# A change to a kernel

A Trainium2 kernel in raw Bass. Each change is traced through the code before it is run; then its result is given, and at the end why.

## The inputs

From the reference program:

~~~python
kernel_name = 'mk_decoder_preln_d2_seqx_r8_617a9c'
~~~

The reference program's inputs, by name, type and shape:

~~~text
x: float32 [8, 256, 128]
ctx_1024: float32 [8, 256, 128]
mask_SxS2_ik0: int32 [256, 256]
L0_attn_A_real: float32 [128]
L0_attn_A_imag: float32 [128]
L0_attn_B: float32 [128, 128]
L0_attn_C: float32 [128, 128]
L0_xattn_Wq: float32 [128, 128]
L0_xattn_bq: float32 [128]
L0_xattn_Wk: float32 [128, 128]
L0_xattn_bk: float32 [128]
L0_xattn_Wv: float32 [128, 128]
L0_xattn_bv: float32 [128]
L0_xattn_Wo: float32 [128, 128]
L0_xattn_bo: float32 [128]
L0_ffn_Wg: float32 [128, 128]
L0_ffn_bg: float32 [128]
L0_ffn_We: float32 [8, 128, 128]
L0_ffn_be: float32 [8, 128]
L1_attn_bv_q: float32 [128]
L1_attn_bv_k: float32 [128]
L1_attn_bv_v: float32 [128]
L1_xattn_Wq: float32 [128, 128]
L1_xattn_bq: float32 [128]
L1_xattn_Wk: float32 [128, 128]
L1_xattn_bk: float32 [128]
L1_xattn_Wv: float32 [128, 128]
L1_xattn_bv: float32 [128]
L1_xattn_Wo: float32 [128, 128]
L1_xattn_bo: float32 [128]
L1_ffn_Wg: float32 [8, 128]
L1_ffn_W1: float32 [8, 256, 128]
L1_ffn_W2: float32 [8, 128, 256]
L1_ffn_W3: float32 [8, 256, 128]
~~~

## The kernel

This version passes the check below. Parts that the changes do not touch are left out, as marked.

~~~python
from contextlib import ExitStack
import concourse.bass as bass
from concourse import mybir
ALU = mybir.AluOpType
ACT = mybir.ActivationFunctionType
AX = mybir.AxisListType
F32 = mybir.dt.float32
BF16 = mybir.dt.bfloat16
I32 = mybir.dt.int32
P = 128
B, S, D = 8, 256, 128
NT = B * S // P
H, HD = 16, 8
E = 8
HID = 256
CAP = B * S // E
# ... lines 17 to 23 left out
SLOT = 16
SLOTS = 2 * B
NTILE = SLOT * SLOTS
LEAD = 24
AT = dict(
# ... lines 29 to 35 left out
    ff_norm=33, ff_apply=35, ff_turn=38, ff_copy=38, ff_logit=41, ff_lcopy=40, ff_max=42, ff_exp=43, ff_hot=43,
    ff_inv=45, ff_hturn=44, ff_hcopy=44, ff_hstore=48, ff_hload=52, ff_mask0=53, ff_mask1=57, ff_mask2=61, ff_mask3=63,
    ff_expert0=64, ff_expert1=64, ff_relu=65, ff_add=64, ff_stats=66,
# ... lines 39 to 45 stand in the diff
            ff_turn=(0, 0), ff_logit=(2, 1), ff_hturn=(2, 0), ff_expert=(0, 1),
            sg_turn=(2, 0), sg_score=(1, None), sg_out=(1, 1), mask=(2, None))
FIRST, END = -60, NTILE + 40
NSSM, NQ, NFF, NSG, NQ1, NMOE = range(6)
NORMS = 6
EARLY = dict(ssm=(0, 8, 4), ctx=(0, 8, 4), k=(0, 5, 4), q=(0, 8, 4))
def due(step, first, count):
    i, left = divmod(step - first, SLOT)
# ... lines 54 to 60 left out
def decoder(nc, a, out):
    ctx = ExitStack()
    with ctx:
        def sb(name, shape, dt=F32):
            return ctx.enter_context(nc.sbuf_tensor(name, shape, dt))
        def sem(name):
            return ctx.enter_context(nc.semaphore(name))
# ... lines 68 to 71 left out
        score_ps = [bank(f"score_ps{i}") for i in range(2)]
        st_ps = [bank(f"st_ps{i}") for i in range(2)]
        pv_ps = bank("pv_ps")
        work_ps = [bank(f"work_ps{i}") for i in range(3)]
        lane_ps, o_ps, t_ps = work_ps[0:2], pv_ps, work_ps[2]
        quad_ps = [o_ps, t_ps]
# ... lines 78 to 91 stand in the diff
        blockf = sb("blockf", [P, P])
        emask = sb("emask", [P, E])
# ... lines 94 to 103 left out
        CQ, CK, CAR, CAI, CSQ, CSK, CV = 0, 2, 4, 5, 6, 7, 8
        sgn = sb("sgn", [P, 4])
        svb = sb("svb", [P, P])
        wg_pad = sb("wg_pad", [P, 248])
# ... lines 108 to 113 left out
        t1, t2 = sb("t1", [P, S]), sb("t2", [P, S])
# ... lines 115 to 117 left out
        z6 = sb("z6", [P, NT, D])
# ... lines 119 to 133 left out
        kraw, qraw = ring("kraw", 2, [P, S]), ring("qraw", 2, [P, S])
# ... lines 135 to 177 left out
        zT6 = oT_all[:, :, :].rearrange("p a (b n) -> p (a b) n", n=P)
        xgT = z_all[:, :, :].rearrange("p a (b n) -> p (a b) n", n=P)
        xg = probs_all[:, 16:24, :].rearrange("p a (b n) -> p (a b) n", n=P)
# ... lines 181 to 200 stand in the diff
        nm8 = sb("nm8", [P, E])
        rs8 = sb("rs8", [P, E])
# ... lines 203 to 205 left out
        def dram(name, shape, dt):
            return nc.dram_tensor(name, shape, dt, kind="Internal").ap()
# ... lines 208 to 214 stand in the diff
        pool_const, pool_step, pool_late = sem("pool_const"), sem("pool_step"), sem("pool_late")
        act_setup, setup_ps, setup_act = sem("act_setup"), sem("setup_ps"), sem("setup_act")
# ... lines 217 to 223 left out
        z_ready = [sem(f"z_ready{i}") for i in range(NORMS)]
# ... lines 225 to 236 left out
        s_psum, s_maxed = sem("s_psum"), sem("s_maxed")
        m_split, mT_psum, m_copied = sem("m_split"), sem("mT_psum"), sem("m_copied")
        m_neg, emx_ready, em_ready = sem("m_neg"), sem("emx_ready"), sem("em_ready")
        st_psum, exp_done = sem("st_psum"), sem("exp_done")
# ... lines 241 to 248 left out
        tanh_done, aw_ready = sem("tanh_done"), sem("aw_ready")
        rows_out = sem("rows_out")
# ... lines 251 to 261 stand in the diff
        up_psum, tanh1_done, hT_ready = sem("up_psum"), sem("tanh1_done"), sem("hT_ready")
        down_psum, y_ready = sem("down_psum"), sem("y_ready")
# ... lines 264 to 272 left out
        SCORE_AT = tuple((pair, qt) for pair in range(8) for qt in range(2))
        def spot(item):
            i, half_ = SPOT[item]
# ... lines 276 to 287 left out
        turn_moe = []
        for src, dst in ((w1n, w1T), (w3n, w3T)):
            turn_moe += [([src[:, i, :] for i in range(4 * j, 4 * j + 4)], dst[:, 4 * j:4 * j + 4, :]) for j in range(4)]
        turn_moe += [([w2n[:, 2 * j + i // 2, P * (i % 2):P * (i % 2) + P] for i in range(4)],
# ... lines 292 to 299 stand in the diff
            return a[n].rearrange("(n o) -> n o", o=1)
        N_SMALL = 13
        @block.sync
        def _(sp):
# ... lines 304 to 315 left out
            sp.dma_start(x_all[:, 2:NT, :], a["x"][1:B].rearrange("b (t p) d -> p (b t) d", p=P)).then_inc(ld_x, 16)
# ... lines 317 to 325 left out
            def store_parts(src_parts, scr, plan, stored):
                slot = 0
                for run in plan:
                    n = len(run)
                    src = src_parts[:, run[0]:run[0] + 1, :].to_broadcast([P, n, S]) if run[0] == run[-1] else \
                        src_parts[:, 0:n, :]
                    sp.dma_start(scr[slot:slot + n].rearrange("s p n -> p s n"), src).then_inc(stored, 16)
# ... lines 333 to 368 left out
            for step in range(FIRST, END):
# ... lines 370 to 390 left out
                if step == AT["moe_load"]:
# ... lines 392 to 394 left out
                    sp.dma_start(w1n[:, :, :], a["L1_ffn_W1"].rearrange("e (t p) c -> p (e t) c", p=P)).then_inc(ld_moe, 16)
                    sp.dma_start(w3n[:, :, :], a["L1_ffn_W3"].rearrange("e (t p) c -> p (e t) c", p=P)).then_inc(ld_moe, 16)
                    sp.dma_start(w2n[:, :, :], a["L1_ffn_W2"].rearrange("e c h -> c e h")).then_inc(ld_moe, 16)
# ... lines 398 to 408 stand in the diff
        def _(pool):
            n = [0]
            def step_(ins):
                n[0] += 1
                ins.then_inc(pool_step, 1)
                pool.wait_ge(pool_step, n[0])
            ts, tt = pool.tensor_scalar, pool.tensor_tensor
            step_(pool.memset(ident[:, :], 0.0))
            step_(pool.affine_select(out=ident[:, :], in_=ident[:, :], compare_op=ALU.not_equal, fill=1.0,
                                     base=0, pattern=[[-1, P]], channel_multiplier=1))
# ... lines 419 to 421 left out
            pool.memset(wg_pad[:, :], 0.0).then_inc(pool_const, 1)
# ... lines 423 to 438 left out
            pool.memset(stk_f[96:128, 0:24 * P], 1.0 + 0x3F80 / float(2 ** 23)).then_inc(pool_const, 1)
            pool.wait_ge(pool_const, 3)
            def constants():
                pool.iota(iota_rev[:, :], pattern=[[-1, P]], base=P, channel_multiplier=0,
                          allow_small_or_imprecise_dtypes=True)
                step_(pool.memset(halfmask[:, :], 0.5))
                for c in (0, 256):
                    ins = pool.affine_select(out=halfmask[:, c:c + P], in_=halfmask[:, c:c + P], compare_op=ALU.is_ge,
                                             fill=0.0, base=0, pattern=[[1, P]], channel_multiplier=-1)
# ... lines 448 to 460 stand in the diff
                                             base=-E * i, pattern=[[-1, E]], channel_multiplier=1))
                step_(pool.tensor_copy(below[:, :].rearrange("p (c e) -> p c e", e=E),
                                       emask[:, :].unsqueeze(1).to_broadcast([P, NT, E])))
                pool.tensor_copy(blockf[:, :], below[:, :])
                step_(pool.tensor_copy(blockb[:, :], below[:, :]))
                pool.affine_select(out=below[:, :].rearrange("p (c e) -> p c e", e=E),
                                   in_=below[:, :].rearrange("p (c e) -> p c e", e=E), compare_op=ALU.is_gt,
                                   fill=0.0, base=0, pattern=[[E, NT], [0, E]], channel_multiplier=-1
# ... lines 469 to 475 left out
            def decayed(b):
                pool.wait_ge(scan_done, b + 1)
                tt(ha[b % 2][:, 0, :], ga[b % 2][:, 0, :], t1[:, :], ALU.mult)
                tt(ha[b % 2][:, 1, :], ga[b % 2][:, 1, :], t2[:, :], ALU.mult).then_inc(h_ready, 1)
            def split(src, parts, done):
# ... lines 481 to 483 left out
                tt(parts[:, 2, :], rest[:, :], parts[:, 1, :], ALU.subtract).then_inc(done, 1)
# ... lines 485 to 492 left out
            def split_max(k):
                pool.wait_ge(s_maxed, SLOT * (k + 1))
# ... lines 495 to 502 left out
                tt(part(2), rest_, part(1), ALU.subtract).then_inc(m_split, 1)
            def masked_part(b):
# ... lines 505 to 507 left out
                tt(em[b % 2][:, :, :, :], mvx[b % 2][:, :, :, :],
                   emx[b % 2][:, :, :].unsqueeze(3).to_broadcast([P, 2, H, 9]), ALU.mult).then_inc(em_ready, 1)
            def add_experts(b):
                pool.wait_ge(relu_done, b + 1)
                tt(xs(b), xs(b), ytmp[b % 2][:, :, :], ALU.add).then_inc(x_ready[NFF], 1)
            def sign_norm(b):
# ... lines 514 to 521 left out
                ins.then_inc(z_ready[NSG], 1)
                pool.wait_ge(z_ready[NSG], b + 1)
# ... lines 524 to 557 left out
            def gather(u):
                pool.indirect_dma_start(out=xg[:, u, :], out_offset=None, in_=zrows[:, :],
                                        in_offset=bass.IndirectOffsetOnAxis(ap=ids[:, u:u + 1], axis=0)
                                        ).then_inc(gathered[u if u < 2 else u // 2 + 1], 16)
            def scatter(u):
                pool.wait_ge(y_ready, u + 1)
                wait(pool, scattered, 32 * (u // 2))
                pool.indirect_dma_start(out=out.rearrange("b s d -> (b s) d"),
                                        out_offset=bass.IndirectOffsetOnAxis(ap=ids[:, u:u + 1], axis=0),
# ... lines 567 to 577 stand in the diff
                scatter(2 * e)
                scatter(2 * e + 1)
# ... lines 580 to 583 left out
        def _(act):
            def copy(o, i):
                return act.activation(o, i, ACT.Copy)
# ... lines 587 to 594 left out
            def turned(i):
                act.wait_ge(setup_ps, i + 1)
                n = len(turn[i][0]) * P
                src, dst = banks[i][:, 0:n].rearrange("p (k n) -> p k n", n=P), turn[i][1]
                if i == 1:
                    src = src.rearrange("p k (h d) -> p k h d", d=HD)
                    dst = dst.rearrange("p k (d h) -> p k h d", d=HD)
                copy(dst, src).then_inc(setup_act, 1)
# ... lines 603 to 607 left out
            act.activation(svs, svrow, ACT.Sign).then_inc(act_setup, 1)
            turned(2)
            def norm_apply(i, b, o):
# ... lines 611 to 614 left out
                ins.then_inc(z_ready[i], 1)
            def z_turned(i, b, o, ps):
                act.wait_ge(zT_psum[i], b + 1)
                copy(o, ps).then_inc(zT_ready[i], 1)
            def context_turned(b):
                act.wait_ge(ctxT_psum, b + 1)
                copy(ctxT[:, b, :], spot("ctx_turn")).then_inc(ctxT_ready, 1)
            def keys(k):
                act.wait_ge(kv_psum, k + 1)
                wait(act, k_split, k - 1)
                act.activation(kraw[k % 2][:, :], spot("kv_mm")[:, 0:S], ACT.Identity,
                               bias=cols[:, CK + k // B:CK + k // B + 1]).then_inc(k_raw, 1)
# ... lines 627 to 629 left out
            def masked_values(b):
                act.wait_ge(mv_psum, b + 1)
                wait(act, em_ready, b - 1)
                copy(mvx[b % 2][:, :, :, :], spot("mv_mm")[:, 0:2 * H * 9]).then_inc(mv_ready, 1)
            def queries(k):
                act.wait_ge(q_psum, k + 1)
                wait(act, q_split, k - 1)
                act.activation(qraw[k % 2][:, :], spot("q_mm"), ACT.Identity,
                               bias=cols[:, CQ + k // B:CQ + k // B + 1]).then_inc(q_raw, 1)
            def maxima_turned(k):
# ... lines 640 to 642 left out
                copy(mT[k % 2][:, :], spot("max_turn")[0:48, :]).then_inc(m_copied, 1)
# ... lines 644 to 646 left out
            def exps(n):
# ... lines 648 to 650 left out
                act.activation(probs[n % 12][:, :, :], st_ps[n % 2][:, :], ACT.Exp, scale=SCALE).then_inc(exp_done, 1)
            def evacuate(n):
                act.wait_ge(pv_done, 2 * n + 2)
                copy(oT_all[:, n % 8, :], pv_ps[:, 0:S]).then_inc(o_evac, 1)
            def attention_turned(k):
# ... lines 656 to 658 left out
                copy(attT[k % 2][:, :], spot("att_turn")).then_inc(attT_ready, 1)
            def logits(b):
                act.wait_ge(lg_psum, b + 1)
                wait(act, hot_ready, b - 1)
                copy(lexp[b % 2][:, :, :], spot("ff_logit")).then_inc(lg_copied, 1)
            def logit_exps(b):
                act.wait_ge(lg_max, b + 1)
                wait(act, lg_exp, b)
                for t in range(2):
                    ins = act.activation(ejunk[:, t, :], lexp[b % 2][:, t, :], ACT.Exp,
                                         bias=lmax[b % 2][:, 2 + t:3 + t], accum_out=lmax[b % 2][:, 4 + t:5 + t])
                ins.then_inc(lg_exp, 1)
            def hot_turned(b):
# ... lines 672 to 675 left out
                copy(hotTb[b % 2][:, :], spot("ff_hturn")[0:E, :]).then_inc(hotT_ready, 1)
# ... lines 677 to 684 left out
            def signs(b):
                act.wait_ge(zT_psum[NSG], b + 1)
                wait(act, sg_psum, b - 1)
                act.activation(kb[b % 2][:, :], spot("sg_turn"), ACT.Sign)
                act.activation(qb[b % 2][:, :], spot("sg_turn"), ACT.Sign, scale=sgn[:, 2:3]).then_inc(zT_ready[NSG], 1)
            def tanhs(b):
                act.wait_ge(sg_psum, b + 1)
# ... lines 692 to 697 stand in the diff
                if 0 <= step < NTILE:
                    exps(step)
# ... lines 700 to 746 left out
                for b in due(step, AT["sg_sign"], B):
                    signs(b)
                for b in due(step, AT["sg_tanh"], B):
# ... lines 750 to 763 stand in the diff
                act.wait_ge(xgT_psum, u + 1)
                copy(xgT[:, u, :], lane_ps[u % 2][:, 0:P]).then_inc(xgT_ready, 1)
            def gated(u):
# ... lines 767 to 769 left out
                act.activation(act1[u % 2], score_ps[u % 2][:, 0:S], ACT.Tanh, scale=0.5).then_inc(tanh1_done, 1)
# ... lines 771 to 778 left out
        def _(pe):
            mm = nc.tensor.matmul
            tr = nc.tensor.transpose
# ... lines 782 to 806 left out
            def z_turn(i, b, z, item):
                pe.wait_ge(z_ready[i], b + 1)
# ... lines 809 to 812 left out
            def drive(b):
                pe.wait_ge(zT_ready[NSSM], b + 1)
                ps = take("ssm_drive", wa_ready, b + 1)
                mm(ps[:, :], wT[:, SB, :], zT_ssm[b % 2], start=True, stop=True).then_inc(w_psum, 1)
# ... lines 817 to 849 left out
            def queries(k):
# ... lines 851 to 853 left out
                mm(ps[:, :], wT[:, WQ + l, :], zT_q[k % 2], start=True, stop=True).then_inc(q_psum, 1)
            def score_tile(n):
# ... lines 856 to 858 left out
                wait(pe, s_maxed, n - 1)
                pair, qt = SCORE_AT[u]
# ... lines 861 to 871 left out
            def st_bias(n):
                wait(pe, exp_done, n - 1)
                mm(st_ps[n % 2][:, :], identb[:, :], mbias[:, n % 2, :].unsqueeze(1).to_broadcast([P, 2, S]),
                   start=True, stop=False)
            def st_tile(n):
# ... lines 877 to 881 left out
                if not masked:
                    wait(pe, exp_done, n - 1)
# ... lines 884 to 888 left out
            def values(n):
                k, q = divmod(n, NQUAD)
                o, i = divmod(q, 2)
                pe.wait_ge(exp_done, 4 * n + 4)
# ... lines 893 to 943 left out
            def hot_turn(b):
                pe.wait_ge(hot_ready, b + 1)
                ps = take("ff_hturn", hotT_ready, b + 1)
                for t in range(2):
                    ins = tr(ps[0:E, P * t:P * t + P], hot[b % 2][:, t, :], ident[:, :])
                ins.then_inc(hotT_psum, 1)
            def experts(b, t):
                ps = take("ff_expert", relu_done, b + 1) if t == 0 else spot("ff_expert")
                y = ps[:, P * t:P * t + P]
                mm(y, hotT[b % 2][:, P * t:P * t + P], b_exp[:, :], start=True, stop=False)
# ... lines 954 to 959 stand in the diff
                mm(ps[:, 0:S], kb[b % 2][:, 0:P], qb[b % 2][:, :], start=True, stop=True)
                mm(ps[:, S:S + P], kb[b % 2][:, P:S], qb[b % 2][:, P:S], start=True, stop=True).then_inc(sg_psum, 1)
            def sign_out(b):
# ... lines 963 to 965 left out
                mm(ps[:, 0:P], w[:, 0:P], v[:, 0, :], start=True, stop=True)
                mm(ps[:, P:2 * P], w[:, P:S], v[:, 0, :], start=True, stop=False)
                mm(ps[:, P:2 * P], w[:, S:384], v[:, 1, :], start=False, stop=True).then_inc(y_psum[NSG], 1)
            for step in range(FIRST, END):
# ... lines 970 to 1018 left out
                    z_turn(NSG, b, z_sg[b % 2], "sg_turn")
                for b in due(step, AT["sg_score"], B):
# ... lines 1021 to 1053 stand in the diff
            pe.wait_ge(pick_ready, 4)
            mm(t_ps[:, 152:153], below[:, :], cum[:, P - 1:P], start=True, stop=True)
            mm(t_ps[:, 160:160 + E], ones[:, :], g[:, 24:24 + E], start=True, stop=True).then_inc(pick_psum, 1)
# ... lines 1057 to 1068 stand in the diff
                    pe.wait_ge(y_ready, u - 1)
                for t in range(2):
                    ins = mm(quad_ps[u % 2][:, 0:P], hT[u % 2][:, t, :], w2T[:, 2 * (u // 2) + t, :],
                             start=(t == 0), stop=(t == 1))
                ins.then_inc(down_psum, 1)
            pe.wait_ge(moe_wT, len(turn_moe))
            def turn_in(u):
# ... lines 1076 to 1081 left out
                tr(lane_ps[u % 2][:, 0:P], xg[:, u, :], ident[:, :]).then_inc(xgT_psum, 1)
# ... lines 1083 to 1102 left out
        def _(dve):
            n = [0]
            def link(ins):
                n[0] += 1
                ins.then_inc(dve_chain, 1)
                dve.wait_ge(dve_chain, n[0])
            ts, tt, stt = dve.tensor_scalar, dve.tensor_tensor, dve.scalar_tensor_tensor
# ... lines 1110 to 1137 left out
            tt(v[M2], v[T1_], v[Z0], ALU.add).then_inc(tab_sq, 1)
# ... lines 1139 to 1169 left out
            def small_weights():
# ... lines 1171 to 1182 left out
                tt(row_parts[:, 2, :, :], row_rest, row_parts[:, 1, :, :], ALU.subtract).then_inc(rows_split, 1)
# ... lines 1184 to 1186 left out
            def mask_bias():
# ... lines 1188 to 1190 left out
                ts(mbias[:, :, :], turned, -1.0, -BIG, ALU.add, ALU.mult).then_inc(mbias_ready, 1)
# ... lines 1192 to 1201 left out
            def residual(i, b, ps):
                dve.wait_ge(y_psum[i], b + 1)
                tt(xs(b), xs(b), ps.rearrange("p (t d) -> p t d", t=2), ALU.add).then_inc(x_ready[i], 1)
# ... lines 1205 to 1207 left out
            def maximum(m):
                k, u = divmod(m, SLOT)
                pair, qt = SCORE_AT[u]
# ... lines 1211 to 1214 left out
                if k < B:
                    dve.tensor_reduce(mx[k % 2][:, qt, 2 * pair:2 * pair + 2], s2, AX.X, ALU.max).then_inc(s_maxed, 1)
                else:
# ... lines 1218 to 1221 left out
                    ins.then_inc(s_maxed, 1)
            def masked_max(b):
                k = B + b
                dve.wait_ge(s_maxed, SLOT * (k + 1))
                wait(dve, em_ready, b - 1)
                ts(emx[b % 2][:, :, :], mx[k % 2][:, :, :], -SCALE, -1.0e-9, ALU.mult, ALU.min).then_inc(m_neg, 1)
            def normalise(k):
# ... lines 1229 to 1239 left out
                tt(a4, t4[:, :, :, 0:HD], r4.unsqueeze(3).to_broadcast([P, 16, 2, HD]), ALU.mult).then_inc(norm_done, 1)
# ... lines 1241 to 1250 left out
            def one_hot(b):
# ... lines 1252 to 1255 left out
                dve.tensor_reduce(hot[b % 2][:, :, :], lhit[:, :, :].rearrange("p t (g e) -> p t e g", e=E),
                                  AX.X, ALU.max).then_inc(hot_ready, 1)
# ... lines 1258 to 1267 left out
            for step in range(FIRST, END):
# ... lines 1269 to 1311 left out
                for b in due(step, AT["sg_add"], B):
                    residual(NSG, b, spot("sg_out"))
# ... lines 1314 to 1357 stand in the diff
            link(dve.tensor_copy(g[:, 5:6], t_ps[:, 148:149]))
            link(ts(cum[:, :], cum[:, :], g[:, 5:6], g[:, 4:5], ALU.add, ALU.is_le))
            link(tt(eq[:, :], eq[:, :], cum[:, :], ALU.mult))
            link(tt(sel[:, :], sel[:, :], eq[:, :], ALU.add))
            dve.wait_ge(gate_exp, 1)
            dve.tensor_tensor_scan(cum[:, :], ones[:, :], sel[:, :], 0.0, ALU.mult, ALU.add)
            link(dve.tensor_tensor_reduce(eq[:, :], ex[:, :], sel[:, :], 1.0, 0.0, ALU.mult, ALU.add, g[:, 22:23]))
            ts(g[:, 24:24 + E], emask[:, :], g[:, 22:23], None, ALU.mult).then_inc(pick_ready, 1)
            dve.wait_ge(pick_psum, 5)
            dve.reciprocal(rs8[:, :], t_ps[:, 160:160 + E])
            link(dve.tensor_copy(g[:, 6:7], t_ps[:, 152:153]))
            link(stt(pos[:, :], cum[:, :], g[:, 6:7], sel[:, :], ALU.add, ALU.mult))
            ts(pos[:, :], pos[:, :], -1.0, None, ALU.add).then_inc(pick_ready, 1)
            dve.wait_ge(pick_psum, 6)
            link(dve.tensor_copy(slot_i[:, :], t_ps[:, 256:384]))
            ts(high_i[:, :], slot_i[:, :], 4, None, ALU.arith_shift_right)
# ... lines 1374 to 1390 stand in the diff
                dve.wait_ge(wslot_ready, u + 1)
                if e >= 2:
# ... lines 1393 to 1395 left out
            for u in range(UNITS):
                dve.wait_ge(ws_psum, u + 1)
                ts(wlog[:, u:u + 1], lane_ps[u % 2][:, S:S + 1], nm8[:, u // 2:u // 2 + 1], None,
                   ALU.add).then_inc(ws_added, 1)
# ... lines 1400 to 1429 left out
~~~

## The check

Each version is built for the chip and then run in the instruction-level simulator with its race detector on. The run must end, and the outputs must be finite and agree with the reference within bounds. A version can fail by a data race, a semaphore race, a deadlock, NaN or inf, wrong values, a read of memory that it has not written, or a refusal by the build. The simulator fills memory that was never written with NaN and refuses most reads of bytes that still belong to an earlier tile. The race detector takes semaphore waits and drains, with what follows from them, as order. Queue order serves between TensorE's matmuls and transposes, except in the row-tile case below; on another engine it does not order a compute instruction's write after an earlier compute instruction's read, whatever the distance. It also counts as data races, when nothing orders them, two engines on one PSUM bank and 32-partition quadrant, reads included; two matmuls from different row tiles of one tiling mode into one bank and quadrant; and two Pool instructions in which different Q7 cores both read or both write the same 16 partitions, the cores being counted from each operand's start partition. A wait on an engine's compute instruction covers its earlier compute instructions. Most reads of SBUF or PSUM bytes last written under another tensor's name are refused, padding included.

## Change 1, to the kernel above

~~~diff
--- before.py
+++ after.py
@@ -39,7 +39,9 @@
     sg_norm=66, sg_turn=74, sg_sign=74, sg_score=76, sg_tanh=77, sg_weight=77, sg_out=83, sg_add=83, sg_stats=85,
     moe_norm=158, moe_apply=165,
     small_read=-52, rows_store=-30, mask_bits=26, mask_turn=32, mask_bias=35,
-    constants=-20, constants_moe=206, moe_load=216,
+    constants=-20, constants_moe=246, moe_load=216,
+    gate_turn0=262, gate_turn1=263, gate_turn2=267, gate_turn3=268,
+    gate_copy0=263, gate_copy1=264, gate_copy2=268, gate_copy3=269,
 )
 SPOT = dict(q_turn=(1, 0), q_mm=(0, 0), max_turn=(0, 0), out_turn=(2, None), att_turn=(0, 0), att_proj=(0, 1),
             ssm_turn=(0, 0), ssm_drive=(1, 0), ssm_read=(1, 1), ctx_turn=(1, 0), kv_mm=(1, None), mv_mm=(0, None),
@@ -78,14 +80,17 @@
         banks = score_ps + st_ps
         def turn_bank(i):
             return (lane_ps + score_ps)[i % 4]
+        GATE = ((range(0, 4), score_ps[0]), (range(4, 8), score_ps[1]), (range(8, 12), st_ps[0]),
+                (range(12, 14), st_ps[1]), (range(14, 16), score_ps[0]))
         ident = sb("ident", [P, P])
         identb = sb("identb", [P, P], BF16)
         ones = sb("ones", [P, P])
         iota_rev = sb("iota_rev", [P, P])
-        iota16 = sb("iota16", [P, 16])
         tokp = sb("tokp", [P, 2])
-        tilec = sb("tilec", [P, NT])
-        digits = sb("digits", [P, 3], I32)
+        tilen = sb("tilen", [P, P])
+        tileb = sb("tileb", [P, P], BF16)
+        signed, room, first = sb("signed", [P, 6]), sb("room", [P, 6]), sb("first", [P, 6])
+        stride, offset = sb("stride", [P, 6, 6]), sb("offset", [P, 6, 6])
         halfmask = sb("halfmask", [P, 384])
         blockb = sb("blockb", [P, P], BF16)
         below = sb("below", [P, P])
@@ -181,20 +186,23 @@
         sc, ex, eq, cum = er[:, 0:P], er[:, P:S], ei[:, 0:P], ei[:, P:S]
         sel, pos = t1[:, 0:P], t1[:, P:S]
         g = sb("g", [P, 64])
-        uthr = sb("uthr", [P, 12], I32)
-        V, DB, F, NF = uthr[:, 0:1], uthr[:, 1:2], uthr[:, 2:5], uthr[:, 5:8]
-        shifted = sb("shifted", [P, 16, 3], I32)
-        cntb = sb("cntb", [P, 4], BF16)
-        cand = [eq, cum, sel]
+        found, tried, base = sb("found", [P, 1]), sb("tried", [P, 6]), sb("base", [P, 6])
+        cntb = sb("cntb", [P, 6], BF16)
+        cand = [eq, cum, sel, pos]
+        upper, lower = kraw[0][:, 0:P], kraw[0][:, P:S]
+        whole, parts_i = kraw[1][:, 0:P], kraw[1][:, P:S].bitcast(I32)
+        key_i, scandj = qraw[0][:, 0:P].bitcast(I32), [qraw[1][:, 0:P], qraw[1][:, P:S]]
         m8 = zT_all[0:1, 7, :]
         probs_b = probs_all[:, :, :].rearrange("p a n -> p (a n)").bitcast(BF16)
-        hot_high = probs_b[:, 0:P * 16].rearrange("p (n k) -> p n k", k=16)
-        hot_low = probs_b[:, P * 16:2 * P * 16].rearrange("p (n k) -> p n k", k=16)
-        place = probs_b[:, 2 * P * 16:4 * P * 16].rearrange("p (v n k) -> p v n k", v=2, k=16)
+        hot_high = probs_b[:, 0:P * 16].rearrange("p (k n) -> p k n", k=16)
+        hot_low = probs_b[:, P * 16:2 * P * 16].rearrange("p (k n) -> p k n", k=16)
+        place = probs_b[:, 2 * P * 16:4 * P * 16].rearrange("p (v k n) -> p v k n", v=2, k=16)
         slot_i, high_i = ei[:, 0:P].bitcast(I32), t2[:, P:S].bitcast(I32)
-        high_f, low_f = t2[:, 0:P], t1[:, P:S]
-        idpair = sb("idpair", [16, 32 * E])
-        idrows = sb("idrows", [16, E, 16], I32)
+        high_f, low_f = (v_.bitcast(BF16)[:, 0:P] for v_ in (t2[:, 0:P], t1[:, P:S]))
+        idpair = sb("idpair", [P, 2, 16, E], BF16)
+        spread = sb("spread", [P, 2, P], BF16)
+        lowmask = sb("lowmask", [P, 16])
+        idspread, idsum = sb("idspread", [P, 4, 16, E]), sb("idsum", [P, 2, 2, E])
         ids = sb("ids", [P, 2 * E], I32)
         wslot = sb("wslot", [P, 2 * E])
         wlog = sb("wlog", [P, 2 * E])
@@ -208,7 +216,6 @@
         kscr = [dram(f"kscr{i}", (SPLITS, P, S), BF16) for i in range(3)]
         qscr = [dram(f"qscr{i}", (SPLITS, P, S), BF16) for i in range(3)]
         hotscr = [dram(f"hotscr{i}", (E, S), BF16) for i in range(2)]
-        idscr = dram("idscr", (E, CAP), I32)
         zrows = dram("zrows", (B * S, D), F32)
         ld_tab, ld_x0, ld_ssm, ld_qk, ld_vo = sem("ld_tab"), sem("ld_x0"), sem("ld_ssm"), sem("ld_qk"), sem("ld_vo")
         ld_small, ld_x, ld_ff, ld_moe = sem("ld_small"), sem("ld_x"), sem("ld_ff"), sem("ld_moe")
@@ -251,11 +258,11 @@
         zT6_psum, zT6_ready = sem("zT6_psum"), sem("zT6_ready")
         pick_ready, pick_psum = sem("pick_ready"), sem("pick_psum")
         nm_ready, gate_exp = sem("nm_ready"), sem("gate_exp")
-        cnt_ready, tot_psum = sem("cnt_ready"), sem("tot_psum")
+        try_ready, cnt_ready, sign_ready, tot_psum = sem("try_ready"), sem("cnt_ready"), sem("sign_ready"), sem("tot_psum")
         moe_turned, moe_wT = sem("moe_turned"), sem("moe_wT")
         hot_low_ready = sem("hot_low_ready")
-        hot_tiles, id_psum, idrows_ready = sem("hot_tiles"), sem("id_psum"), sem("idrows_ready")
-        ids_stored, ids_ready = sem("ids_stored"), sem("ids_ready")
+        hot_tiles, id_psum, idpair_ready = sem("hot_tiles"), sem("id_psum"), sem("idpair_ready")
+        idspread_psum, ids_ready = sem("idspread_psum"), sem("ids_ready")
         ws_added = sem("ws_added")
         gathered = [sem(f"gathered{i}") for i in range(E + 1)]
         xgT_psum, xgT_ready, ws_psum, wslot_ready = sem("xgT_psum"), sem("xgT_ready"), sem("ws_psum"), sem("wslot_ready")
@@ -292,8 +299,11 @@
                       w2T[:, 4 * j:4 * j + 4, :]) for j in range(4)]
         UNITS = 2 * E
         AHEAD = 7
-        TP = 9
-        DIGITS = [(b, 2) for b in range(29, 0, -2)] + [(0, 1)]
+        TP = 4
+        STRIDES = [7 ** i for i in range(5, -1, -1)]
+        SIGNS = (1.0, 1.0, 1.0, 1.0, -1.0, -1.0)
+        NTRY, NVEC = len(SIGNS), 4
+        NSTEP = 2 * len(STRIDES)
         def row_of(n):
             return a[n].rearrange("(o n) -> o n", o=1)
         def col_of(n):
@@ -398,11 +408,6 @@
             sp.wait_ge(z_ready[NMOE], B)
             sp.dma_start(zrows.rearrange("(t p) d -> p t d", p=P), z6[:, :, :]).then_inc(rows_out, 16)
             sp.dma_start(out.rearrange("b (t p) d -> p (b t) d", p=P), x_all[:, :, :]).then_inc(rows_out, 16)
-            sp.wait_ge(idrows_ready, 1)
-            sp.dma_start(idscr.rearrange("e (h l) -> h e l", l=16), idrows[:, :, :]).then_inc(ids_stored, 16)
-            sp.wait_ge(ids_stored, 16)
-            sp.dma_start(ids[:, :].rearrange("p (e i) -> p e i", i=2), idscr.rearrange("e (p i) -> p e i", i=2)
-                         ).then_inc(ids_ready, 16)
             sp.wait_ge(rows_out, 32)
             sp.wait_ge(scattered, 16 * UNITS)
         @block.gpsimd
@@ -448,13 +453,26 @@
                 ins.then_inc(pool_late, 1)
                 pool.wait_ge(pool_late, 1)
             def constants_moe():
-                pool.iota(iota16[:, :], pattern=[[1, 16]], base=0, channel_multiplier=0,
-                          allow_small_or_imprecise_dtypes=True)
                 pool.iota(tokp[:, :], pattern=[[0, 2]], base=0, channel_multiplier=1,
                           allow_small_or_imprecise_dtypes=True)
-                pool.iota(tilec[:, :], pattern=[[1, NT]], base=0, channel_multiplier=0,
-                          allow_small_or_imprecise_dtypes=True)
-                pool.iota(digits[:, :], pattern=[[1, 3]], base=1, channel_multiplier=0)
+                step_(pool.iota(tilen[:, :].rearrange("p (c e) -> p c e", e=E), pattern=[[1, NT], [0, E]], base=0,
+                                channel_multiplier=0, allow_small_or_imprecise_dtypes=True))
+                pool.tensor_copy(tileb[:, :], tilen[:, :])
+                step_(pool.memset(spread[:, :, :], 1.0))
+                v_ = spread[:, :, :].rearrange("p u (g l) -> p u g l", l=16)
+                step_(pool.affine_select(out=v_, in_=v_, compare_op=ALU.is_ge, fill=0.0, base=0,
+                                         pattern=[[-64, 2], [-8, 8], [0, 16]], channel_multiplier=1))
+                step_(pool.affine_select(out=v_, in_=v_, compare_op=ALU.is_ge, fill=0.0, base=7,
+                                         pattern=[[64, 2], [8, 8], [0, 16]], channel_multiplier=-1))
+                for j, sign_ in enumerate(SIGNS):
+                    pool.memset(room[:, j:j + 1], CAP - 0.5 if sign_ > 0 else 2 * CAP - B * S - 1.0)
+                    pool.memset(signed[:, j:j + 1], sign_)
+                    for i, d in enumerate(STRIDES):
+                        off = (j + 1) * d if sign_ > 0 else 0.5 - (j + 1) * d
+                        pool.memset(offset[:, i, j:j + 1], off)
+                        pool.memset(stride[:, i, j:j + 1], sign_ * d)
+                        if i == 0:
+                            pool.memset(first[:, j:j + 1], off - sign_ * 2.0 ** 15)
                 step_(pool.memset(emask[:, :], 0.0))
                 for i in range(NT):
                     step_(pool.affine_select(out=emask[:, :], in_=emask[:, :], compare_op=ALU.not_equal, fill=1.0,
@@ -567,11 +585,10 @@
                                         in_=ysc[u // 2 % 2][:, u % 2, :], in_offset=None, compute_op=ALU.add,
                                         ).then_inc(scattered, 16)
             pool.wait_ge(hot_low_ready, 1)
-            tt(place[:, 1, 0:E * TP, :].rearrange("p (c e) k -> p c (e k)", e=E),
-               hot_low[:, 0:E * TP, :].rearrange("p (c e) k -> p c (e k)", e=E),
-               tilec[:, 0:TP].unsqueeze(2).to_broadcast([P, TP, E * 16]), ALU.mult).then_inc(hot_tiles, 1)
+            tt(place[:, 1, 0:TP, :], hot_low[:, 0:TP, :], tileb[:, :].unsqueeze(1).to_broadcast([P, TP, P]),
+               ALU.mult).then_inc(hot_tiles, 1)
             pool.wait_ge(rows_out, 32)
-            pool.wait_ge(ids_ready, 16)
+            pool.wait_ge(ids_ready, 1)
             for u in range(AHEAD):
                 gather(u)
             for e in range(E):
@@ -692,6 +709,10 @@
                 wait(act, y_psum[NSG], b - 1)
                 act.activation(aw[b % 2][:, :], spot("sg_score")[:, 0:384], ACT.Tanh,
                                scale=2.0 / float(D) ** 0.5).then_inc(tanh_done, 1)
+            def gate_copy(j):
+                act.wait_ge(zT6_psum, j + 1)
+                tiles, ps = GATE[j]
+                copy(zT6[:, tiles.start:tiles.stop, :], ps[:, 0:P * len(tiles)]).then_inc(zT6_ready, 1)
             for step in range(FIRST, END):
                 if step == 0:
                     act.wait_ge(rows_ld, 48)
@@ -750,14 +771,23 @@
                     tanhs(b)
                 for b in due(step, AT["moe_apply"], B):
                     norm_apply(NMOE, b, z6s(b))
-            for j in range(4):
-                act.wait_ge(zT6_psum, j + 1)
-                copy(zT6[:, 4 * j:4 * j + 4, :], banks[j][:, :]).then_inc(zT6_ready, 1)
+                for j in range(4):
+                    if step == AT[f"gate_copy{j}"]:
+                        gate_copy(j)
+            gate_copy(4)
+            for n in range(NSTEP):
+                key, k = (upper, whole)[n // len(STRIDES)], n % len(STRIDES)
+                f = tried if k > 0 else (first, offset[:, 0, :])[n // len(STRIDES)]
+                act.wait_ge(try_ready, n + 1)
+                with nc.allow_low_precision(reason="a sum of 128 signs is a whole number of at most 8 bits"):
+                    for j in range(NVEC, NTRY):
+                        ins = act.activation(scandj[j - NVEC], key, ACT.Sign, bias=f[:, j:j + 1],
+                                             accum_out=cntb[:, j:j + 1])
+                ins.then_inc(sign_ready, 1)
+                act.wait_ge(moe_turned, n + 1)
+                copy(turn_moe[n][1], turn_bank(n)[:, :].rearrange("p (k n) -> p k n", n=P)).then_inc(moe_wT, 1)
             act.wait_ge(nm_ready, 1)
             act.activation(ex[:, :], sc[:, :], ACT.Exp, bias=g[:, 2:3]).then_inc(gate_exp, 1)
-            for i in range(len(turn_moe)):
-                act.wait_ge(moe_turned, i + 1)
-                copy(turn_moe[i][1], turn_bank(i)[:, :].rearrange("p (k n) -> p k n", n=P)).then_inc(moe_wT, 1)
             act.wait_ge(hot_low_ready, 1)
             act.activation(place[:, 0, :, :], hot_low, ACT.Copy, scale=tokp[:, 0:1]).then_inc(hot_tiles, 1)
             def turned_in(u):
@@ -954,6 +984,24 @@
                 for e in range(E):
                     ins = mm(y, zm[:, e, P * t:P * t + P], w_exp[:, e, :], start=False, stop=(e == E - 1))
                 ins.then_inc(y_psum[NFF], 1)
+            def gate_turn(j):
+                tiles, ps = GATE[j]
+                pe.wait_ge(z_ready[NMOE], tiles.stop // 2)
+                if j == 0:
+                    pe.wait_ge(s_maxed, NTILE)
+                if j == 2:
+                    pe.wait_ge(exp_done, NTILE)
+                if j == 4:
+                    pe.wait_ge(zT6_ready, 1)
+                for k, c in enumerate(tiles):
+                    ins = tr(ps[:, P * k:P * k + P], z6[:, c, :], ident[:, :])
+                ins.then_inc(zT6_psum, 1)
+            def gate_scores(j):
+                pe.wait_ge(zT6_ready, j + 1)
+                for c in GATE[j][0]:
+                    ins = mm(o_ps[:, 0:P], wg_pad[:, 120 - E * c:248 - E * c], zT6[:, c, :], start=(c == 0),
+                             stop=(c == NT - 1))
+                return ins
             def sign_scores(b):
                 pe.wait_ge(zT_ready[NSG], b + 1)
                 ps = take("sg_score", tanh_done, b + 1)
@@ -1021,33 +1069,31 @@
                     sign_scores(b)
                 for b in due(step, AT["sg_out"], B):
                     sign_out(b)
-            pe.wait_ge(z_ready[NMOE], B)
+                for j in range(4):
+                    if step == AT[f"gate_turn{j}"]:
+                        gate_turn(j)
+            for j in range(4):
+                gate_scores(j)
+            gate_turn(4)
+            gate_scores(4).then_inc(pick_psum, 1)
+            pe.wait_ge(ld_moe, 48)
             pe.wait_ge(pool_late, 2)
-            for j in range(4):
-                for k in range(4):
-                    ins = tr(banks[j][:, P * k:P * k + P], z6[:, 4 * j + k, :], ident[:, :])
-                ins.then_inc(zT6_psum, 1)
-            for c in range(NT):
-                if c % 4 == 0:
-                    pe.wait_ge(zT6_ready, c // 4 + 1)
-                ins = mm(o_ps[:, 0:P], wg_pad[:, 120 - E * c:248 - E * c], zT6[:, c, :], start=(c == 0), stop=(c == NT - 1))
-            ins.then_inc(pick_psum, 1)
-            pe.wait_ge(pick_ready, 1)
-            tr(t_ps[0:1, 0:P], g[:, 0:1], ident[:, :]).then_inc(pick_psum, 1)
-            pe.wait_ge(pick_ready, 2)
-            mm(t_ps[:, 128:129], m8[0:1, P:2 * P], ones[0:1, 0:1], start=True, stop=True)
-            mm(t_ps[:, 136:136 + E], ones[0:1, :], m8[0:1, P:P + E], start=True, stop=True).then_inc(pick_psum, 1)
-            pe.wait_ge(ld_moe, 48)
-            for step_ in range(1 + len(DIGITS)):
-                n = 1 if step_ == 0 else 2 ** DIGITS[step_ - 1][1] - 1
-                pe.wait_ge(cnt_ready, step_ + 1)
-                mm(o_ps[:, 256:256 + n], blockb[:, :], cntb[:, 0:n], start=True, stop=True).then_inc(tot_psum, 1)
-                if step_ < len(turn_moe):
-                    if step_ >= 4:
-                        pe.wait_ge(moe_wT, step_ - 3)
-                    for k, src in enumerate(turn_moe[step_][0]):
-                        ins = tr(turn_bank(step_)[:, P * k:P * k + P], src, ident[:, :])
-                    ins.then_inc(moe_turned, 1)
+            for n in range(NSTEP):
+                if n >= 4:
+                    pe.wait_ge(moe_wT, n - 3)
+                for k, src in enumerate(turn_moe[n][0]):
+                    ins = tr(turn_bank(n)[:, P * k:P * k + P], src, ident[:, :])
+                ins.then_inc(moe_turned, 1)
+                pe.wait_ge(cnt_ready, n + 1)
+                pe.wait_ge(sign_ready, n + 1)
+                mm(o_ps[:, 256:256 + NTRY], blockb[:, :], cntb[:, :], start=True, stop=True).then_inc(tot_psum, 1)
+                if n == 0:
+                    pe.wait_ge(pick_ready, 1)
+                    tr(t_ps[0:1, 0:P], g[:, 0:1], ident[:, :]).then_inc(pick_psum, 1)
+                if n == 2:
+                    pe.wait_ge(pick_ready, 2)
+                    mm(t_ps[:, 128:129], m8[0:1, P:2 * P], ones[0:1, 0:1], start=True, stop=True)
+                    mm(t_ps[:, 136:136 + E], ones[0:1, :], m8[0:1, P:P + E], start=True, stop=True).then_inc(pick_psum, 1)
             pe.wait_ge(pick_ready, 3)
             mm(t_ps[:, 144:145], blockf[:, :], g[:, 20:21], start=True, stop=True)
             mm(t_ps[:, 148:149], below[:, :], cum[:, P - 1:P], start=True, stop=True).then_inc(pick_psum, 1)
@@ -1057,12 +1103,14 @@
             pe.wait_ge(pick_ready, 5)
             tr(t_ps[:, 256:384], pos[:, :], ident[:, :]).then_inc(pick_psum, 1)
             pe.wait_ge(hot_tiles, 3)
-            for e in range(E):
-                for c in range(NT):
-                    n = E * c + e
-                    ins = mm(st_ps[0][0:16, 32 * e:32 * e + 32].rearrange("p (v k) -> p v k", v=2), hot_high[:, n, :],
-                             place[:, :, n, :], start=(c == 0), stop=(c == NT - 1))
+            for c in range(NT):
+                ins = mm(st_ps[0][:, 0:S].rearrange("p (v k e) -> p v k e", v=2, e=E), hot_high[:, :, E * c:E * c + E],
+                         place[:, :, :, E * c:E * c + E], start=(c == 0), stop=(c == NT - 1))
             ins.then_inc(id_psum, 1)
+            pe.wait_ge(idpair_ready, 1)
+            for u in range(2):
+                ins = mm(st_ps[1][:, S * u:S * u + S], spread[:, u, :], idpair[:, :, :, :], start=True, stop=True)
+            ins.then_inc(idspread_psum, 1)
             def down(u):
                 pe.wait_ge(hT_ready, u + 1)
                 if u >= 2:
@@ -1314,44 +1362,53 @@
                 for b in due(step, AT["sg_stats"], B):
                     stats_after(NSG, b)
             dve.wait_ge(pool_late, 2)
-            for k, (b, _) in enumerate(DIGITS):
-                ts(shifted[:, k, :], digits[:, :], b, None, ALU.logical_shift_left)
+            dve.tensor_reduce(lowmask[:, :], ident[:, :].rearrange("p (j l) -> p l j", l=16), AX.X, ALU.max)
             dve.wait_ge(pick_psum, 1)
             link(dve.tensor_copy(sc[:, :], o_ps[:, 0:P]))
-            dve.tensor_reduce(g[:, 0:1], sc[:, :], AX.X, ALU.max).then_inc(pick_ready, 1)
-            dve.wait_ge(pick_psum, 2)
-            link(dve.tensor_reduce(m8[0:1, 0:E], t_ps[0:1, 0:P].rearrange("p (c e) -> p e c", e=E), AX.X, ALU.max))
-            ts(m8[0:1, P:2 * P].rearrange("p (c e) -> p c e", e=E), m8[0:1, 0:E].unsqueeze(1).to_broadcast([1, NT, E]),
-               -1.0, None, ALU.mult).then_inc(pick_ready, 1)
-            dve.wait_ge(pick_psum, 3)
-            dve.tensor_copy(nm8[:, :], t_ps[:, 136:136 + E])
-            dve.tensor_copy(g[:, 2:3], t_ps[:, 128:129]).then_inc(nm_ready, 1)
-            room = float(CAP) - 0.5
-            ts(eq[:, :], sc[:, :], 0.0, None, ALU.is_ge, ALU.add, accum_out=cntb[:, 0:1]).then_inc(cnt_ready, 1)
-            dve.wait_ge(tot_psum, 1)
-            link(ts(V, o_ps[:, 256:257], room, -1.0, ALU.is_lt, ALU.mult))
-            width = 2 ** DIGITS[0][1] - 1
-            link(tt(F[:, 0:width], shifted[:, 0, 0:width], V.to_broadcast([P, width]), ALU.bitwise_xor))
-            for k, (b, bits) in enumerate(DIGITS):
-                width = 2 ** bits - 1
-                for j in range(width):
-                    ins = ts(cand[j], sc[:, :], F[:, j:j + 1].bitcast(F32), None, ALU.is_ge, ALU.add,
-                             accum_out=cntb[:, j:j + 1])
+            link(ts(key_i, sc[:, :].bitcast(I32), 31, 1, ALU.arith_shift_right, ALU.logical_shift_right))
+            link(tt(key_i, key_i, sc[:, :].bitcast(I32), ALU.bitwise_xor))
+            link(ts(parts_i, key_i, 16, None, ALU.arith_shift_right))
+            dve.tensor_copy(upper, parts_i).then_inc(try_ready, 1)
+            dve.memset(found[:, :], -2.0 ** 15)
+            def meanwhile(m):
+                if m == 0:
+                    dve.tensor_reduce(g[:, 0:1], sc[:, :], AX.X, ALU.max).then_inc(pick_ready, 1)
+                if m == 1:
+                    dve.wait_ge(pick_psum, 2)
+                    link(dve.tensor_reduce(m8[0:1, 0:E], t_ps[0:1, 0:P].rearrange("p (c e) -> p e c", e=E), AX.X, ALU.max))
+                if m == 2:
+                    ts(m8[0:1, P:2 * P].rearrange("p (c e) -> p c e", e=E),
+                       m8[0:1, 0:E].unsqueeze(1).to_broadcast([1, NT, E]), -1.0, None, ALU.mult).then_inc(pick_ready, 1)
+                if m == 3:
+                    link(ts(key_i, key_i, 65535, None, ALU.bitwise_and))
+                if m == 4:
+                    dve.tensor_copy(lower, key_i)
+                if m == 7:
+                    dve.wait_ge(pick_psum, 3)
+                    dve.tensor_copy(nm8[:, :], t_ps[:, 136:136 + E])
+                    dve.tensor_copy(g[:, 2:3], t_ps[:, 128:129]).then_inc(nm_ready, 1)
+            for m in range(NSTEP):
+                half_, k = divmod(m, len(STRIDES))
+                key = (upper, whole)[half_]
+                f = tried if k > 0 else (first, offset[:, 0, :])[half_]
+                dve.wait_ge(try_ready, m + 1)
+                for j in range(NVEC):
+                    ins = ts(cand[j], key, f[:, j:j + 1], None, ALU.is_ge, ALU.add, accum_out=cntb[:, j:j + 1])
                 ins.then_inc(cnt_ready, 1)
-                if k + 1 < len(DIGITS):
-                    after = 2 ** DIGITS[k + 1][1] - 1
-                    tt(NF[:, 0:after], shifted[:, k + 1, 0:after], V.to_broadcast([P, after]), ALU.bitwise_xor)
-                dve.wait_ge(tot_psum, k + 2)
-                link(ts(g[:, 44:44 + width], o_ps[:, 256:256 + width], room, None, ALU.is_ge, ALU.add, accum_out=g[:, 47:48]))
-                link(ts(DB, g[:, 47:48], float(2 ** b), None, ALU.mult))
-                if k + 1 < len(DIGITS):
-                    tt(V, V, DB, ALU.bitwise_xor)
-                    link(tt(F[:, 0:after], NF[:, 0:after], DB.to_broadcast([P, after]), ALU.bitwise_xor))
-                else:
-                    link(tt(V, V, DB, ALU.bitwise_xor))
-            thr = V.bitcast(F32)
-            ts(sel[:, :], sc[:, :], thr, None, ALU.is_gt, ALU.add, accum_out=g[:, 20:21])
-            link(ts(eq[:, :], sc[:, :], thr, None, ALU.is_equal))
+                if k + 1 < len(STRIDES):
+                    stt(base[:, :], signed[:, :], found[:, 0:1], offset[:, k + 1, :], ALU.mult, ALU.add)
+                meanwhile(m)
+                dve.wait_ge(tot_psum, m + 1)
+                link(stt(g[:, 40:46], o_ps[:, 256:256 + NTRY], 1.0, room[:, :], ALU.mult, ALU.is_ge, accum_out=g[:, 47:48]))
+                if k + 1 < len(STRIDES):
+                    stt(tried[:, :], stride[:, k, :], g[:, 47:48], base[:, :], ALU.mult, ALU.add).then_inc(try_ready, 1)
+                link(stt(found[:, :], g[:, 47:48], float(STRIDES[k]), found[:, :], ALU.mult, ALU.add))
+                if m == len(STRIDES) - 1:
+                    link(ts(whole, upper, found[:, 0:1], 65536.0, ALU.subtract, ALU.mult))
+                    dve.memset(found[:, :], 0.0)
+                    tt(whole, whole, lower, ALU.add).then_inc(try_ready, 1)
+            ts(sel[:, :], whole, found[:, 0:1], None, ALU.is_gt, ALU.add, accum_out=g[:, 20:21])
+            link(ts(eq[:, :], whole, found[:, 0:1], None, ALU.is_equal))
             dve.tensor_tensor_scan(cum[:, :], ones[:, :], eq[:, :], 0.0, ALU.mult, ALU.add).then_inc(pick_ready, 1)
             dve.wait_ge(pick_psum, 4)
             ts(g[:, 4:5], t_ps[:, 144:145], -1.0, float(CAP), ALU.mult, ALU.add)
@@ -1374,17 +1431,25 @@
             link(ts(slot_i[:, :], slot_i[:, :], 15, None, ALU.bitwise_and))
             dve.tensor_copy(high_f, high_i[:, :])
             link(dve.tensor_copy(low_f, slot_i[:, :]))
-            every = iota16[:, :].unsqueeze(1).to_broadcast([P, P, 16])
-            tt(hot_low, low_f.unsqueeze(2).to_broadcast([P, P, 16]), every, ALU.is_equal).then_inc(hot_low_ready, 1)
-            tt(hot_high, high_f.unsqueeze(2).to_broadcast([P, P, 16]), every, ALU.is_equal)
+            for k in range(16):
+                ins = ts(hot_low[:, k, :], low_f, float(k), None, ALU.is_equal)
+            ins.then_inc(hot_low_ready, 1)
+            for k in range(16):
+                ts(hot_high[:, k, :], high_f, float(k), None, ALU.is_equal)
             dve.wait_ge(hot_low_ready, 1)
-            tt(place[:, 1, E * TP:P, :].rearrange("p (c e) k -> p c (e k)", e=E),
-               hot_low[:, E * TP:P, :].rearrange("p (c e) k -> p c (e k)", e=E),
-               tilec[:, TP:NT].unsqueeze(2).to_broadcast([P, NT - TP, E * 16]), ALU.mult).then_inc(hot_tiles, 1)
+            tt(place[:, 1, TP:16, :], hot_low[:, TP:16, :], tileb[:, :].unsqueeze(1).to_broadcast([P, 16 - TP, P]),
+               ALU.mult).then_inc(hot_tiles, 1)
             dve.wait_ge(id_psum, 1)
-            link(dve.tensor_copy(idpair[:, :], st_ps[0][0:16, 0:32 * E]))
-            pair = idpair[:, :].rearrange("p (e v k) -> p e v k", v=2, k=16)
-            stt(idrows[:, :, :], pair[:, :, 1, :], float(P), pair[:, :, 0, :], ALU.mult, ALU.add).then_inc(idrows_ready, 1)
+            tt(idpair[:, :, :, :].rearrange("p v k e -> p (v k) e"),
+               st_ps[0][:, 0:S].rearrange("p (n e) -> p n e", e=E),
+               emask[:, :].unsqueeze(1).to_broadcast([P, 32, E]), ALU.mult).then_inc(idpair_ready, 1)
+            dve.wait_ge(idspread_psum, 1)
+            link(tt(idspread[:, :, :, :], st_ps[1][:, :].rearrange("p (n l e) -> p n l e", n=4, e=E),
+                    lowmask[:, :].unsqueeze(1).unsqueeze(3).to_broadcast([P, 4, 16, E]), ALU.mult))
+            link(dve.tensor_reduce(idsum[:, :, :, :].rearrange("p u v e -> p (u v) e"),
+                                   idspread[:, :, :, :].rearrange("p n l e -> p n e l"), AX.X, ALU.add))
+            stt(ids[:, :].rearrange("p (e u) -> p u e", u=2), idsum[:, :, 1, :], float(P), idsum[:, :, 0, :],
+                ALU.mult, ALU.add).then_inc(ids_ready, 1)
             def weigh(u):
                 e = u // 2
                 dve.wait_ge(down_psum, u + 1)
~~~

### Trace

1. The diff, in order.
 - AT: `constants_moe` moves from 206 to 246; gate_turn and gate_copy steps are added.
 - `GATE`: five tile groups over score_ps and st_ps.
 - Buffers: iota16, tilec, digits, uthr, shifted, idrows and idscr go. tilen, tileb, signed, room, first, stride, offset, found, tried, base, spread, lowmask, idspread and idsum come. kraw and qraw are reused; hot_high, hot_low and place become k-major.
 - Semaphores: try_ready, sign_ready, idpair_ready and idspread_psum come; ids_stored and idrows_ready go.
 - SP: the id round trip goes.
 - Pool: new constants, a smaller `place` share, and a wait of `ids_ready, 1`.
 - ACT: gate_copy, Sign counts and moe copies in the search loop.
 - PE: gate turns inside the loop, 12 search steps, new id matmuls.
 - DVE: key transform, base-7 search, id extraction.

2. Gate groups. Tiles 0-3, 4-7, 8-11, 12-13 and 14-15 wait for `tiles.stop // 2` = 2, 4, 6, 7, 8. B = 8, with MOE applies at 165 + 16b: b=6 at 261, before the turn at 268. Score_ps[0] is guarded by `s_maxed, NTILE`, st_ps by `exp_done, NTILE`, and group 4 by `zT6_ready, 1`. ACT copies at 263, 264, 268, 269, each one step after its turn. No cycle forms.

3. zT6 lies over oT_all. Does gate_copy3 (tiles 12 and 13, oT slot 6) overwrite attention data still to be read? Slot 6 last holds n=30, which belongs to k=15. The residual of b=7 must be complete for `moe_norm` at 270. The exact out_turn step is left out. PE issues gate_turn3 at 268, and ACT waits on its increment, which covers earlier PE reads. It closes if out_turn precedes 268, as its place early in the chain to 270 indicates.

4. Search arithmetic. The key is bits ^ ((bits>>31)>>>1), which is monotone. Upper is in [-32768, 32767]. Strides are 16807, 2401, 343, 49, 7, 1 with six trials each, covering 117648, more than 65536. Vector trials compare key >= T against CAP-0.5 = 255.5. Sign trials use bias 0.5-T, never zero, so the sum is 2*count-2048 and the threshold 2*256-2048-1 = -1537 is right. Row counts of at most 128 are exact in bf16. Also tried = signed*(found + d*count) + offset[k+1], as wanted. For the second half, whole = (upper-found)*65536 + lower is exact near the threshold, and rounding far away keeps the side.

5. Semaphores of the loop. PE n=0: turns, waits cnt_ready 1 and sign_ready 1, raises tot_psum 1, then waits pick_ready 1, which DVE gives in `meanwhile(0)` before its tot_psum wait. DVE m=1 waits pick_psum 2, given by PE at n=0. PE n=2 waits pick_ready 2, given in meanwhile(2). DVE m=7 waits pick_psum 3, given at n=2. PE n=4 needs moe_wT 1, n=11 needs 8. `turn_moe` has 4+4+4 = 12 entries, equal to NSTEP. No deadlock.

6. Buffers across steps. The tot_psum wait covers DVE and ACT reads of `tried` and the PE read of cntb before they are rewritten. `link(stt(g[:, 40:46]...))` covers `base`, which `tried` reads next. At m=5, `dve.memset(found[:, :], 0.0)` stands before the `tt(whole...)` that raises try_ready 7; the DVE wait at m=6 covers it.

7. Does the first memset of `found` have such a cover? The lines are `dve.tensor_copy(upper, parts_i).then_inc(try_ready, 1)` and then `dve.memset(found[:, :], -2.0 ** 15)`, with no increment. At m=0 DVE waits `try_ready, 1`, met by the copy, which stands before the memset. Four `ts` follow, whose cnt_ready increment DVE does not wait on. Then `stt(base[:, :], signed[:, :], found[:, 0:1], offset[:, 1, :]...)` reads found. The first wait covering the memset is the one for tot_psum 1, behind the read. The Trainium skill says on its Vector engine page that DRAIN does not make a same-engine read-after-write safe, although it measures one intervening op as removing the staleness. The detector counts waits and drains as order; neither stands here. With four ops between, values would be right, but the pair has no recorded order.

8. Is the memset ordered through another engine? ACT and PE at step 0 wait try_ready 1 and cnt_ready 1. The latter covers the memset, but only for PE; DVE hears back through tot_psum 1, after `stt(base)`. The pair stays unordered on every schedule.

9. Ids. Matmul rows are high*8+e', columns (v, low, e). emask keeps e'=e. For u, spread keeps p in [64u+8g, 64u+8g+7], i.e. high 8u+g, at output g*16+l. lowmask picks low = p mod 16, so slot 128u+p lands in ids[p, 2e+u]. Tokens up to 127 and tiles up to 15 are exact in bf16. Unselected pos = -1 gives high -1, matching no k. The slot order differs from before, but gather and scatter share ids.

10. PSUM in the id part. st_ps[0] was last read by gate_copy(2) and st_ps[1] by gate_copy(3), both behind PE's zT6_ready waits. The second spread matmul clears bits only. The 256-column outputs fit a bank. `hot_tiles, 3` collects Pool, ACT and DVE, and the DVE increment covers hot_high. Closed.

11. Pool constants. The unstepped memsets and tileb are covered by later `step_` waits, and pool_late 2 gates DVE and PE. ACT's reads of `first` follow through try_ready. The sum behaviour of accum_out in the new `stt` is left open here, and any aliasing of w1T rests on unseen lines.

12. Weighing. The search, handshakes and id layout hold. The fault found is the read of `found` at m=0 with no wait after its memset, met on every schedule in the first search step. What remains open is whether the detector credits four intervening Vector instructions for a read after a write; by the stated terms it takes waits and drains. The forecast is a data race on `found`.

Verdict before the run: it fails with a data race (chance of passing: 41 in 100).

### Result

The version was refused by the build.

~~~text
AssertionError: matmul: the stationary operand (lhsT) lowers to [[12288, 128], [128, 16], [1, 8]], which must be a [K, M] pattern with exactly one free dimension (got 3 dims including the partition dim); slice or rearrange lhsT so its free dims merge (the compiler back end: "RHS AP can only have one free dimension")
  line 1492, in kernel: decoder(nc, aps, out)
  line 808, in decoder: @block.tensor
  line 1107, in _: ins = mm(st_ps[0][:, 0:S].rearrange("p (v k e) -> p v k e", v=2, e=E), hot_high[:, :, E * c:E * c + E],
~~~

## Trying a fix

The message refuses the stationary operand `hot_high[:, :, E * c:E * c + E]`, named at line 1107. Its [12288, 128] is the partition dimension; [128, 16] is the step and count of k, and [1, 8] those of e. They could merge only if the k step were 8, but the change's layout `(k n)` puts 128 elements between successive k. The old `hot_high[:, n, :]` had one contiguous free dimension. A repair must put all 16 * 8 values of one tile c side by side, still ordered k then e, since `emask` and `spread` expect row 8 * high + e'. Layout `(c k e)` supplies that without another copy. The other printed new stationary operand, `spread[:, u, :]`, is already one run. Step 7's separate gap is also closed, by placing the `found` memset before the copy that raises `try_ready`.

~~~diff
--- before.py
+++ after.py
@@ -195,5 +195,5 @@
         m8 = zT_all[0:1, 7, :]
         probs_b = probs_all[:, :, :].rearrange("p a n -> p (a n)").bitcast(BF16)
-        hot_high = probs_b[:, 0:P * 16].rearrange("p (k n) -> p k n", k=16)
+        hot_high = probs_b[:, 0:P * 16].rearrange("p (c k e) -> p k c e", k=16, e=E)
         hot_low = probs_b[:, P * 16:2 * P * 16].rearrange("p (k n) -> p k n", k=16)
         place = probs_b[:, 2 * P * 16:4 * P * 16].rearrange("p (v k n) -> p v k n", v=2, k=16)
@@ -1105,5 +1105,5 @@
             pe.wait_ge(hot_tiles, 3)
             for c in range(NT):
-                ins = mm(st_ps[0][:, 0:S].rearrange("p (v k e) -> p v k e", v=2, e=E), hot_high[:, :, E * c:E * c + E],
+                ins = mm(st_ps[0][:, 0:S].rearrange("p (v k e) -> p v k e", v=2, e=E), probs_b[:, P * c:P * c + P],
                          place[:, :, :, E * c:E * c + E], start=(c == 0), stop=(c == NT - 1))
             ins.then_inc(id_psum, 1)
@@ -1369,6 +1369,6 @@
             link(tt(key_i, key_i, sc[:, :].bitcast(I32), ALU.bitwise_xor))
             link(ts(parts_i, key_i, 16, None, ALU.arith_shift_right))
+            dve.memset(found[:, :], -2.0 ** 15)
             dve.tensor_copy(upper, parts_i).then_inc(try_ready, 1)
-            dve.memset(found[:, :], -2.0 ** 15)
             def meanwhile(m):
                 if m == 0:
@@ -1436,5 +1436,5 @@
             ins.then_inc(hot_low_ready, 1)
             for k in range(16):
-                ts(hot_high[:, k, :], high_f, float(k), None, ALU.is_equal)
+                ts(hot_high[:, k, :, :], high_f.rearrange("p (c e) -> p c e", e=E), float(k), None, ALU.is_equal)
             dve.wait_ge(hot_low_ready, 1)
             tt(place[:, 1, TP:16, :], hot_low[:, TP:16, :], tileb[:, :].unsqueeze(1).to_broadcast([P, 16 - TP, P]),
~~~

Each tile now gives the PE one contiguous run of 128 bf16 values, and the 16 writes cover the same 2048 elements, so rows, totals and the `hot_tiles` cover stay as before. The moving operand's v and k merge at step 128, leaving two free dimensions. The wait for `try_ready` 1 now covers the memset of `found`. The main risk is a fault that the refused build hid, in the `accum_out` of the new `stt` or in buffers reused on left-out lines. Chance of passing: 72 in 100.

The patched version passed the check.

The run confirms that the build accepts the operand and that the check finds no fault in the patched version, which was not run on a chip. The patch cures the fault and keeps the change's one matmul per tile; of the change it gives up only the plain `(k n)` layout of `hot_high`. The moved memset of `found` was not tested alone, so the run does not prove that it was needed; it puts one memset before the copy that raises `try_ready`. The reordering took three edits: the view, the 16 writes and the slice given to the matmul. The try said that the values must lie side by side; the build's rule asks only that the free dims merge into one, so one even step between the 128 values would also meet it.

## Why change 1 failed

The deciding rule comes from the build's message: the stationary operand must be a [K, M] pattern whose free dimensions merge into one. Before the change `hot_high[:, n, :]` met it, because fixing n left k as the only free dimension. The change takes all 16 k and eight n of the k-major view, at steps 128 and 1, and these two dimensions do not merge, while the moving operand `place[:, :, :, E * c:E * c + E]` may keep more than one free dimension.

On a chip. The build refuses this version, so no program exists and nothing reaches a chip.

The trace in hindsight. The gap is in steps 9 and 10. Step 9 read the matmul's rows as high*8+e' and checked only the logical index, which holds; step 10 checked banks and the 256-column outputs. Neither wrote out the strides of the stationary operand, though the view and the slice give them on paper. Step 12's statement that the id layout holds is therefore false for the build. Step 12 also forecast a data race, which is not what the check reported.

Steps 7 and 8 named a race: `dve.memset(found[:, :], -2.0 ** 15)` after the increment of `try_ready`, then `stt(base[:, :], ...)` reading `found` with no covering wait. The build stopped first, so no run shows whether the detector would report it. The patched version does not have the gap: its memset stands before the copy whose increment DVE waits for.

Step 3 made its close depend on out_turn preceding 268, and step 11 left open the `accum_out` of the new `stt` and left the aliasing of w1T to unseen lines. The check of the patched version reported no fault in either, but the printed lines alone settle neither.

To carry over. When a layout change re-slices a matmul's stationary operand, write out its [step, count] pairs and check that the free dims merge into one, before checking what the product means.
